# A change to a kernel

A Trainium2 kernel in raw Bass. Each change is traced through the code before it is run; then its result is given, and at the end why.

## The inputs

The reference program's inputs, by name, type and shape:

~~~text
L0_attn_x: float32 [1, 2048, 128]
L0_attn_ln1_w: float32 [128]
L0_attn_mu_r: float32 [128]
L0_attn_mu_k: float32 [128]
L0_attn_mu_v: float32 [128]
L0_attn_mu_w: float32 [128]
L0_attn_mu_g: float32 [128]
L0_attn_Wr: float32 [128, 128]
L0_attn_Wk: float32 [128, 128]
L0_attn_Wv: float32 [128, 128]
L0_attn_Wg: float32 [128, 128]
L0_attn_Wo: float32 [128, 128]
L0_attn_w0: float32 [128]
L0_attn_wA: float32 [128, 64]
L0_attn_wB: float32 [64, 128]
L0_attn_u: float32 [16, 8]
L0_attn_gn_w: float32 [16, 8]
L0_attn_gn_b: float32 [16, 8]
L0_attn_ln2_w: float32 [128]
L0_attn_ffn_w1: float32 [128, 512]
L0_attn_ffn_w2: float32 [512, 128]
L0_ffn_w_switch: float32 [128, 8]
L0_ffn_b_switch: float32 [8]
L0_ffn_w1: float32 [8, 128, 512]
L0_ffn_b1: float32 [8, 512]
L0_ffn_w2: float32 [8, 512, 128]
L0_ffn_b2: float32 [8, 128]
L0_c: float32 [1, 128]
L0_wmod: float32 [128, 768]
L1_attn_in_proj_w: float32 [512, 128]
L1_attn_conv_w: float32 [256, 1, 4]
L1_attn_conv_b: float32 [256]
L1_attn_x_proj_w: float32 [296, 256]
L1_attn_dt_proj_w: float32 [256, 8]
L1_attn_dt_proj_b: float32 [256]
L1_attn_A_log: float32 [256, 16]
L1_attn_D_param: float32 [256]
L1_attn_out_proj_w: float32 [128, 256]
L1_ffn_gate_w: float32 [16, 128]
L1_ffn_expert_bias: float32 [16]
L1_ffn_w_gate: float32 [16, 128, 128]
L1_ffn_w_up: float32 [16, 128, 128]
L1_ffn_w_down: float32 [16, 128, 128]
L1_ffn_shared_gate_w: float32 [128, 128]
L1_ffn_shared_up_w: float32 [128, 128]
L1_ffn_shared_down_w: float32 [128, 128]
L1_c: float32 [1, 128]
L1_wmod: float32 [128, 768]
~~~

## The kernel

This version passes the check below. Parts that the changes do not touch are left out, as marked.

~~~python
# ... lines 1 to 3 stand in the diff
P = 128
T = 2048
N = 512
NCH = T // N
WD_AT = 38600
ARENA_W = WD_AT + 3 * 17 * P
NT = T // P
H, DK = 16, 8
LORA = 64
F = 512
NF = F // P
E0 = 8
CAP = int(0.5 * T / E0)
EPS_LN, EPS_RMS, EPS_GN = 1e-5, 1e-6, 1e-5
GATE_FLOOR = 0.25
NS = 16
DI = 2
KC = 4
DTR = 8
E1, TOPK = 16, 8
# ... lines 24 to 45 stand in the diff
H_RING = 3
WD_PARTS, WD_STEP = 9, 6
SPLIT_AT = {18 + 4 * k: k for k in range(WD_PARTS)}
CARRY_TURNS = 2
# ... lines 50 to 52 left out
GATE_ACT = {2: ("gate", 0, 1), 3: ("gate", 1, 1), 4: ("gate", 0, 2), 6: ("gate", 1, 2), 8: ("gate", 0, 3), 10: ("gate", 1, 3),
# ... lines 54 to 57 left out
C_RING, DBU_RING, PR_RING, ST_RING = 4, 6, 2 * LAG, 8
ROUTE_SCALE = 2.826
# ... lines 60 to 67 left out
WC = {"in": 2 * DI * P, "xp": DI * (DI * P + 3 * 2 * NS + DTR), "dtp": DI * P, "out": DI * P, "gate": E1, "g_bias": NT // NCH * E1}
# ... lines 69 to 71 left out
def columns(widths):
    at, out = 0, {}
# ... lines 74 to 92 left out
def one(*steps):
    return [(s, 0) for s in steps]
def sequences():
    pe, act, dve, pool = [], [], [], []
    engines = {"pe": pe, "act": act, "dve": dve, "pool": pool}
    def add(to, *parts):
        for part in parts:
# ... lines 100 to 178 left out
    conv = lambda c, i: ([("xb1_scaled", i)] if c else []) + [(f"conv{c}_{j}", i) for j in range(KC - 1)]
# ... lines 180 to 185 left out
    add(act, [("sqE", 0)], ln_rs(0), [("sqE", 1)], ln_rs(1), xb_copy(0), [("sqE", 2)], ln_rs(2), xb_copy(1), [("sqE", 3)], ln_rs(3), one("a_exp"),
        xb_copy(2), u(0), xb_copy(3), z_silu(0), raw(0), u(1), [("gate0_tanh", 0)], raw(1), u(2), [("gate1_tanh", 0)], raw(2), u(3),
        [("bc_mid", 0)], sp(0), raw(3), [("bc_mid", 1)], sp(1), [("bc_mid", 2), ("bc_mid", 3)], sp(2), sp(3))
    add(dve, [("kept_x", 0), ("kept_x", 1)], sums(0), places(3), one("xb_zero"), [("kept_x", 2)], sums(1), norm_e(0), [("kept_x", 3)], sums(2), norm_e(1), sums(3), conv(0, 0), norm_e(2), conv(1, 0), norm_e(3),
        conv(0, 1), conv(1, 1), conv(0, 2), conv(1, 2), [("bc_r1", 0)], conv(0, 3), conv(1, 3), one("a_neg", "st_zero"), [("bc_r1", 1), ("bc_r1", 2), ("bc_r1", 3)],
# ... lines 191 to 198 stand in the diff
        mi, e = divmod(m, E1 + 1)
        if q < NQ:
            act += [(f"c_copy{n}", i), (f"dec{n}_0", i), (f"dec{n}_1", i)]
            pe += [(f"b{n}", i), (f"c{n}", i)]
            if q < LAG:
# ... lines 204 to 224 stand in the diff
        side_add("act", q)
# ... lines 226 to 233 stand in the diff
            act.append((f"h_hi{(m - 1) % (E1 + 1)}", (m - 1) // (E1 + 1)))
        if q + 1 < NQ:
            dve.append((f"dbu{(q + 1) % NS}", (q + 1) // NS))
        if q < NQ:
            dve += [(f"st{n}_0", i), (f"st{n}_1", i)]
            pool += [(f"sc{n}_0", i), (f"sc{n}_1", i)]
            if q in STEP_POOL:
                pool.append(STEP_POOL[q])
# ... lines 242 to 250 stand in the diff
            pool.append((f"h_lo{e}", mi))
            if mi and e == LAG_E + 1:
                dve.append(("x_out", mi - 1))
    dve.append(("x_out", NCH - 1))
    return {"pe": pe, "act": act, "dve": dve, "pool": pool}
SCALE_AT = NT - 5
# ... lines 257 to 264 stand in the diff
    f32r = mybir.dt.float32r
    ALU = mybir.AluOpType
    ACT = mybir.ActivationFunctionType
    AX = mybir.AxisListType.X
    SEQ = sequences()
    count = {step: (e, k + 1) for e, steps in SEQ.items() for k, step in enumerate(steps)}
    assert len(count) == sum(map(len, SEQ.values()))
# ... lines 272 to 275 left out
    wc_at, wc_n = columns(WC)
    ctx = ExitStack()
    with ctx:
        def sb(name, shape, dt=f32):
            return ctx.enter_context(nc.sbuf_tensor(name, shape, dt))
        def sem(name):
            return ctx.enter_context(nc.semaphore(name))
# ... lines 283 to 285 left out
        rows = nc.dram_tensor("weight_rows", (NCH * E1, N), f32, kind="Internal").ap()
# ... lines 287 to 294 left out
        def upto(step, i=0):
            engine, n = count[step, i]
            return finished[engine], n
        def done(step, i=0):
            engine, n = count[step, i]
            assert order[engine].pop(0) == (step, i), (step, i)
            return finished[engine], 1
# ... lines 302 to 307 left out
        X = sb("x", [P, T])
        vec = sb("vec", [P, len(VEC)])
        core = sb("core", [P, core_n])
        mod = sb("mod", [P, 12])
        mtmp = sb("mtmp", [P, 24])
        wC = sb("wC", [P, wc_n])
# ... lines 314 to 317 left out
        ABASE = sb("abase", [P, DI * NS])
# ... lines 319 to 324 left out
        ps = ctx.enter_context(nc.psum_tensor("ps", [P, 8 * N], f32))
        def col(name):
            k = VEC.index(name)
            return vec[:, k:k + 1]
        def area(at, n):
            return ARENA[:, at:at + n]
        def CORE_(name):
            a, w = core_at[name]
            return core[:, a:a + w]
        def C(name, part=slice(None)):
            a, w = cst_at[name]
            return cst[part, a:a + w]
        def W(name, part=slice(None)):
# ... lines 338 to 342 left out
        def WC_(name):
            a, w = wc_at[name]
            return wC[:, a:a + w]
        wd_flat = over_arena("wD", WD_AT, 3 * (E1 + 1) * P, f32r)
        SV = T + 1
        S = area(0, DK * SV).rearrange("p (v t) -> p v t", v=DK)
# ... lines 349 to 352 left out
        at = DK * SV
# ... lines 354 to 379 left out
        TB, HB, SLB, SCB = DEC, V, M2, K
        place_of = lambda i: PTS[(0, 1, 2, 0)[i]]
        HT = over_arena("h_turned", WD_AT, 2 * T, f32r).rearrange("p (s t) -> p s t", s=2)
        OH1 = over_arena("onehot", WD_AT + 2 * T, T, f32r).rearrange("p (s c) -> p s c", s=2)
        YB = over_arena("y", WD_AT, 2 * E0 * P, f32r).rearrange("p (s e m) -> p s e m", s=2, e=E0)
        Y32 = area(33000, 2 * P).rearrange("p (s m) -> p s m", s=2)
        at = DK * SV + 7 * T
        BUF = area(at, E0 * CAP)
        HS = area(at + 1024, 2 * N).rearrange("p (s f t) -> p s f t", s=2, f=NF)
# ... lines 389 to 401 left out
        at = wide_at
        U, Z, DTG, DU = (area(at + j * DI * T, DI * T).rearrange("p (c t) -> p c t", c=DI) for j in range(4))
# ... lines 404 to 413 left out
        PRC = ring(area(prc_at, PR_RING * N), PR_RING)
# ... lines 415 to 420 left out
        HD, TF = Z[:, 0, :], Z[:, 1, :]
        x_parts = over_arena("x_parts", wide_at, 2 * T, f32r).rearrange("p (s t) -> p s t", s=2)
        w_parts = [w.rearrange("p (k m) -> p k m", k=WM) for w in (over_arena("w_hi", whi_at, WM * P, f32r), wd_flat)]
        at = 16400 + 2 * DI * T
        HWP = over_arena("h_parts", at, 8 * N, f32r).rearrange("p (s r t) -> p s r t", s=2, r=4)
        at += DI * T
        HH, HW, SG = (ring(area(at + k * H_RING * N, n * N), n) for k, n in enumerate((H_RING, H_RING, 2)))
        assert at + (2 * H_RING + 2) * N <= wide_at + 4 * DI * T
# ... lines 429 to 440 stand in the diff
            return ps[0:rows, (4 * h + i) * N:(4 * h + i + 1) * N]
        def bank(b, lo=0, hi=P):
            return ps[lo:hi, b * N:(b + 1) * N]
        modcol = lambda layer, k: mod[:, 6 * layer + k:6 * layer + k + 1]
        SA, CA, GA, SB_, CB, GB = range(6)
        block = ctx.enter_context(nc.Block())
        def bcast(col2, e):
            return col2.unsqueeze(2).to_broadcast([P, col2.shape[1], e])
# ... lines 449 to 452 left out
        def _(sp):
# ... lines 454 to 504 left out
        def _(pe):
            mm = nc.tensor.matmul
# ... lines 507 to 520 left out
            for layer in range(2):
                for k in range(6):
                    j = 6 * layer + k
                    last = mm(ps[:, 7 * N + j:7 * N + j + 1], wmod[:, layer, k * P:(k + 1) * P],
# ... lines 525 to 542 left out
            for q in range(NR + LAG_R - 1):
                i, v = q // DK, ORDER[q % DK]
                if q < NR:
                    if q >= 4:
                        pe.wait_ge(*column("spread_copy{}" if kv_aside(q - 4) else "scan{}", q - 4))
                    for part, ready in enumerate(("v_hi", "v_lo")):
                        pe.wait_ge(*upto(ready, i))
                        last = mm(bank(4 + q % 4), spread_r[:, v * P:(v + 1) * P], ch(v_parts[:, part, :], i), start=(part == 0), stop=(part == 1))
# ... lines 551 to 601 left out
            for t in range(NT):
                pe.wait_ge(*upto("modD", t // 4))
                last = mm(ps[:, t * E0:(t + 1) * E0], HB[:, t * P:(t + 1) * P], CB_("w_switch"), start=True, stop=True)
# ... lines 605 to 607 left out
                nc.tensor.transpose(ps[:, 4 * N + t * P:4 * N + (t + 1) * P], HB[:, t * P:(t + 1) * P], CORE_("eye")).then_inc(*done("h_turn", t))
# ... lines 609 to 616 left out
            nc.tensor.transpose(bank(1, 0, NT)[:, 2 * P:3 * P], tiny(9), CORE_("eye")).then_inc(*done("slot_turn"))
            for t in range(NT):
                if t == SCALE_AT:
                    pe.wait_ge(*upto("r_scale"))
                    nc.tensor.transpose(bank(2, 0, NT)[:, 2 * P:3 * P], tiny(4), CORE_("eye")).then_inc(*done("scale_turn"))
                pe.wait_ge(*upto("onehot", t))
                pe.wait_ge(*upto("h_turned_lo", t // 4))
                for part in range(2):
                    for j in range(2):
                        last = mm(bank(3 * j), HT[:, part, t * P:(t + 1) * P], OH1[:, t % 2, j * N:(j + 1) * N],
# ... lines 627 to 631 left out
            def e_up(e):
                for f in range(NF):
                    last = mm(bank(6 + e % 2)[:, f * P:(f + 1) * P], w1B[:, e, f * P:(f + 1) * P], BUF[:, e * CAP:(e + 1) * CAP], start=True, stop=True)
# ... lines 635 to 638 left out
            for e in range(E0):
# ... lines 640 to 645 left out
                for f in range(NF):
                    last = mm(o, HS[:, e % 2, f, :], w2B[:, e, f, :], start=(f == 0), stop=(f == NF - 1))
# ... lines 648 to 651 left out
            def combine(i):
                for e in range(E0):
                    pe.wait_ge(*upto(f"place{e}", i))
                    for part in range(2):
                        last = mm(half(0, i), YB[:, part, e, :], place_of(i)[:, e, :], start=(e == 0 and part == 0), stop=(e == E0 - 1 and part == 1))
# ... lines 657 to 692 left out
            def x_proj(out, i, col0, rows, cs=range(DI)):
                for c in cs:
                    b = c * XPW + col0
                    last = mm(out, WC_("xp")[:, b:b + rows], ch(U[:, c, :], i), start=(c == 0), stop=(c == DI - 1))
# ... lines 697 to 724 left out
            def gates(q):
                for step, i in GATE_PE.get(q, ()):
                    if step[0] == "z":
                        c = int(step[1])
                        pe.wait_ge(*upto(f"gate{c}_tanh", NCH - 1))
                        if i != 2:
                            pe.wait_ge(*upto(f"z{c}_half", {3: 2, 1: 3}[i]))
                        a = wc_at["in"][0] + DI * P
                        mm(bank(2 + c), wC[:, a + c * P:a + (c + 1) * P], ch(HC, i), start=True, stop=True).then_inc(*done(step, i))
                        continue
                    c = int(step[4])
                    split = (f"gate{c}a", i) in halves
                    cs = range(DI) if not split else range(1) if step[-1] == "a" else range(1, DI)
                    if 0 in cs and i > 1:
                        pe.wait_ge(*upto(f"gate{c}_tanh", i - 1))
                    x_proj(bank(2 + c), i, c * P, P, cs).then_inc(*done(step, i))
# ... lines 741 to 754 stand in the diff
                    pe.wait_ge(*upto(f"gated_{c}", i))
# ... lines 756 to 788 stand in the diff
                        pe.wait_ge(*upto(*wait_lo))
                    r = mm(out, w_parts[wp][:, k, :], x[xp], start=start and (wp, xp) == (0, 0), stop=stop and last)
                return r
# ... lines 792 to 804 stand in the diff
                if m == 0:
                    pe.wait_ge(*upto(f"dbu{NS - 1}", NCH - 1))
                elif m == 1:
# ... lines 808 to 816 stand in the diff
                if n == 0:
                    pe.wait_ge(*upto("bc_lo", i))
                for kind, b, last_use, row in ("b", 4, "dbu{}", n), ("c", 5, "c_copy{}", NS + n):
                    if q:
                        pe.wait_ge(*turn(last_use, q - 1))
                    mm(bank(b), sel[:, row, :], BC[:, i * N:(i + 1) * N], start=True, stop=True).then_inc(*done(f"{kind}{n}", i))
                if q >= LAG:
# ... lines 824 to 835 stand in the diff
        def _(act):
            A = nc.scalar.activation
            def square_of(step, src, dst, waits, i):
# ... lines 839 to 844 left out
            def rsqrt_of(k, h, buf, eps, waits, i):
                for w in waits:
                    act.wait_ge(*upto(w, i))
                A(ch(buf, i), half(h, i), ACT.Ln, bias=eps).then_inc(*done(f"ln{k}", i))
# ... lines 849 to 961 left out
            def e_relu(e):
# ... lines 963 to 965 left out
                for f in range(NF):
                    last = A(HS[:, e % 2, f, :], bank(6 + e % 2)[:, f * P:(f + 1) * P], ACT.Relu, bias=expert_b1(e, f))
# ... lines 968 to 1046 left out
            def sq_f(i):
                act.wait_ge(*upto("centreF", i))
                A(ch(TF, i), bank(2 * (i % 2) + 1), ACT.Square).then_inc(*done("sqF", i))
            def rs_f(i):
                if i in (0, NCH - 1):
                    nc.scalar.preload_act_table_set("natural_log_exp_and_others")
                act.wait_ge(*upto("varF", i))
                A(ch(TF, i), bank(2 * (i % 2)), ACT.Ln, bias=col("eps5")).then_inc(*done("lnF", i))
                act.wait_ge(*upto("lnF", i))
# ... lines 1056 to 1070 stand in the diff
                act.wait_ge(*upto(f"c{n}", i))
                if q >= C_RING:
                    act.wait_ge(*turn("sc{}_1", q - C_RING))
                A(CBR[:, q % C_RING, :], bank(5), ACT.Copy).then_inc(*done(f"c_copy{n}", i))
                for c in range(DI):
                    if q:
                        act.wait_ge(*turn(f"st{{}}_{c}", q - 1))
                    if n == 0:
                        act.wait_ge(*upto(f"dtg_{c}", i))
                    A(bank(6 + c), ch(DTG[:, c, :], i), ACT.Exp,
                      scale=ABASE[:, c * NS + n:c * NS + n + 1]).then_inc(*done(f"dec{n}_{c}", i))
            def split(k):
                act.wait_ge(wd_loaded[k], 16)
                A(w_parts[0][:, wd_part(k), :], raw_part(k), ACT.Copy).then_inc(*done("w_hi", k))
            def turned(i):
                act.wait_ge(*upto("g_turn", i))
# ... lines 1087 to 1102 stand in the diff
            nc.scalar.preload_act_table_set("silu_and_others")
            def h_hi(q):
                i, e = divmod(q, E1 + 1)
                act.wait_ge(*upto(f"hw{e}" if e < E1 else f"hh{e}", i))
                if q >= 4:
                    act.wait_ge(*expert("hd{}", q - 4))
                A(HWP[:, 0, q % 4, :], (HW if e < E1 else HH)[:, q % H_RING, :], ACT.Copy).then_inc(*done(f"h_hi{e}", i))
            for q in range(TURNS):
                i, e = divmod(q, E1 + 1)
                side_work(NQ + q)
                act.wait_ge(*upto(f"hg{e}", i))
# ... lines 1114 to 1117 left out
                    h_hi(q - 1)
            h_hi(TURNS - 1)
        @block.vector
# ... lines 1121 to 1130 stand in the diff
            nc.vector.reciprocal(mtmp[:, 0:2], mtmp[:, 2:4]).then_inc(*done("c_recip"))
            dve.wait_ge(*upto("c_recip"))
            tt(mtmp[:, 4:6], mtmp[:, 0:2], vec[:, VEC.index("c0"):VEC.index("c1") + 1], ALU.mult).then_inc(*done("c_silu"))
            dve.wait_ge(*upto("mod"))
            nc.vector.tensor_copy(mod[:], ps[:, 7 * N:7 * N + 12]).then_inc(*done("mod_copy"))
# ... lines 1136 to 1140 left out
            ts(m3[:, :, 1], m3[:, :, 1], 1.0, None, ALU.add).then_inc(*done("mod_ca"))
            ts(g3, m3[:, :, 2], 0.0, None, ALU.is_ge).then_inc(*done("mod_sign"))
            dve.wait_ge(*upto("mod_sign"))
            ts(s3, g3, 2.0, -1.0, ALU.mult, ALU.add).then_inc(*done("mod_sign2"))
# ... lines 1145 to 1294 left out
            def e_relu(e):
# ... lines 1296 to 1298 left out
                for f in range(NF):
                    last = ts(HS[:, e % 2, f, :], bank(6 + e % 2)[:, f * P:(f + 1) * P], expert_b1(e, f), 0.0, ALU.add, ALU.max)
# ... lines 1301 to 1375 left out
            for c in range(DI):
                dve.wait_ge(*upto(f"sp_{c}", 0))
                stt(ch(DTG[:, c, :], 0), ch(DTG[:, c, :], 0), 2.0, step_size(c, 0), ALU.add, ALU.mult).then_inc(*done(f"dtg_{c}", 0))
            def dbu(q):
                i, n = divmod(q, NS)
# ... lines 1381 to 1383 left out
                if q >= DBU_RING // DI:
                    dve.wait_ge(*turn("st{}_1", q - DBU_RING // DI))
                a = (DI * q) % DBU_RING
                tt(DBU[:, a:a + DI, :], bank(4).unsqueeze(1).to_broadcast([P, DI, N]), DU[:, :, i * N:(i + 1) * N],
                   ALU.mult).then_inc(*done(f"dbu{n}", i))
            def x_mamba(i):
                dve.wait_ge(*upto("m_out", i))
                stt(ch(X, i), bank(2 * (i % 2)), modcol(1, GA), ch(X, i), ALU.mult, ALU.add).then_inc(*done("x_mamba", i))
# ... lines 1392 to 1400 stand in the diff
                for c in range(DI):
                    k = 2 * n + c
                    dve.wait_ge(*upto(f"dec{n}_{c}", i))
# ... lines 1404 to 1406 left out
                    nc.vector.tensor_tensor_scan(ST[:, k % ST_RING, :], bank(6 + c), DBU[:, (2 * q + c) % DBU_RING, :], CARRY[:, k:k + 1],
                                                 ALU.mult, ALU.add).then_inc(*done(f"st{n}_{c}", i))
            def carried(q):
# ... lines 1410 to 1451 stand in the diff
                states(q)
# ... lines 1453 to 1458 stand in the diff
                k = q % 2
                side_work(NQ + q)
                dve.wait_ge(*upto(f"silu{e}", i))
                dve.wait_ge(*upto(f"hu{e}", i))
# ... lines 1463 to 1465 left out
                tt(HH[:, h, :], bank(6 + k), SG[:, k, :], ALU.mult).then_inc(*done(f"hh{e}", i))
                if e < E1:
                    dve.wait_ge(*upto(f"hh{e}", i))
                    r = i * E1 + e
                    dve.wait_ge(row_loaded[r % W_SLOTS], 16 * (r // W_SLOTS + 1))
                    tt(HW[:, h, :], ROW[r % W_SLOTS], HH[:, h, :], ALU.mult).then_inc(*done(f"hw{e}", i))
                if i and e == LAG_E + 1:
# ... lines 1473 to 1475 left out
        def _(pool):
# ... lines 1477 to 1521 left out
            def dtg(c, i):
                pool.wait_ge(*upto(f"gate{c}_two", i))
                mul(ch(DTG[:, c, :], i), ch(DTG[:, c, :], i), step_size(c, i)).then_inc(*done(f"dtg_{c}", i))
            def du(c, i):
# ... lines 1526 to 1528 left out
                mul(ch(DU[:, c, :], i), ch(U[:, c, :], i), step_size(c, i)).then_inc(*done(f"du_{c}", i))
            def z_full(c, i):
                pool.wait_ge(*upto(f"z{c}_one", i))
                mul(ch(Z[:, c, :], i), ch(Z[:, c, :], i), ZT[c, i]).then_inc(*done(f"z{c}_full", i))
            bc_lo(0)
            for c in range(DI):
                du(c, 0)
            for i in range(1, NCH):
# ... lines 1537 to 1544 stand in the diff
                    pool.wait_ge(*upto(f"st{n}_{c}", i))
                    pool.wait_ge(*upto(f"c_copy{n}", i))
                    if q >= LAG:
                        pool.wait_ge(*turn(f"y{{}}_{c}", q - LAG))
                    mul(PRC[:, (2 * q + c) % PR_RING, :], ST[:, (2 * q + c) % ST_RING, :], CBR[:, q % C_RING, :]).then_inc(*done(f"sc{n}_{c}", i))
            def x_lo(i):
                pool.wait_ge(*upto("x_hi", i))
                nc.gpsimd.tensor_tensor(ch(x_parts[:, 1, :], i), ch(HD, i), ch(x_parts[:, 0, :], i).bitcast(f32), ALU.subtract).then_inc(*done("x_lo", i))
            def split(k):
                pool.wait_ge(*upto("w_hi", k))
                nc.gpsimd.tensor_tensor(w_parts[1][:, wd_part(k), :], raw_part(k), w_parts[0][:, wd_part(k), :].bitcast(f32),
                                        ALU.subtract).then_inc(*done("w_lo", k))
            def carry(q):
# ... lines 1558 to 1567 stand in the diff
                times_c(q)
                if q in STEP_POOL:
                    name, i = STEP_POOL[q]
# ... lines 1571 to 1576 left out
                side_work(q)
            for q in range(TURNS):
                i, e = divmod(q, E1 + 1)
                side_work(NQ + q)
# ... lines 1581 to 1586 left out
def kernel(**inputs):
# ... lines 1588 to 1611 left out
    dtp = np.zeros((P, DI * P), np.float32)
    dtp[BC3:BC3 + DTR] = M["dt_proj_w"].T
    wc = {"in": M["in_proj_w"].T, "xp": xp, "dtp": dtp, "out": M["out_proj_w"].T.reshape(DI, P, P).transpose(1, 0, 2).reshape(P, -1),
          "gate": F1["gate_w"].T, "g_bias": np.broadcast_to(np.tile(F1["expert_bias"], NT // NCH), (P, NT // NCH * E1))}
    wC = np.concatenate([wc[n] for n in WC], 1)
# ... lines 1617 to 1619 left out
    for c in range(DI):
        part = slice(c * P, (c + 1) * P)
# ... lines 1622 to 1625 left out
    eye = np.eye(P, dtype=np.float32)
# ... lines 1627 to 1639 left out
    core = np.concatenate([c[n].astype(np.float32) for n in CORE], 1)
# ... lines 1641 to 1656 left out
    for name, v in arrays.items():
        arrays[name] = v = np.ascontiguousarray(v)
        aps.append(nc.dram_tensor(f"in_{name}", v.shape, mybir.dt.from_np(v.dtype), kind="ExternalInput").ap())
# ... lines 1660 to 1663 left out
~~~

## The check

Each version is built for the chip and then run in the instruction-level simulator with its race detector on. The run must end, and the outputs must be finite and agree with the reference within bounds. A version can fail by a data race, a semaphore race, a deadlock, NaN or inf, wrong values, a read of memory that it has not written, or a refusal by the build. The simulator fills memory that was never written with NaN and refuses most reads of bytes that still belong to an earlier tile.

## Change 1, to the kernel above

~~~diff
--- before.py
+++ after.py
@@ -1,3 +1,4 @@
+import itertools
 from contextlib import ExitStack
 import concourse.bass as bass
 from concourse import mybir
@@ -24,22 +25,34 @@
 NQ = NCH * NS
 TURNS = NCH * (E1 + 1)
 LAG = 4
-SIDE = {"pe": {9: ["m_out"], 11: ["centreF"], 13: ["varF"], 15: ["g_router"]},
-        "act": {11: ["sqF"], 12: ["lnF", "rsF"], 14: ["g_act", "x_hi"]},
-        "dve": {4: ["skip_0", "skip_1"], 8: ["x_mamba"], 12: ["normF", "modF"]},
-        "pool": {5: ["gated_0", "gated_1"], 15: ["x_lo"]}}
-LAST_SIDE = {"pe": {10: ["m_out"], 13: ["centreF"], 16: ["varF"], 19: ["g_router"]},
-             "act": {14: ["sqF"], 17: ["lnF", "rsF"], 20: ["g_act", "x_hi"]},
-             "dve": {4: ["skip_0", "skip_1"], 11: ["x_mamba"], 18: ["normF", "modF"]},
-             "pool": {5: ["gated_0", "gated_1"], 21: ["x_lo"]}}
-def side_steps(engine, q):
-    return [(list(table[engine]).index(q - (i + 1) * NS), i) for i in range(NCH)
-            for table in (SIDE if i < NCH - 1 else LAST_SIDE,) if q - (i + 1) * NS in table[engine]]
-def side_names(engine, k, i):
-    return list((SIDE if i < NCH - 1 else LAST_SIDE)[engine].values())[k]
-GATE_AT = {start + k: (i, k) for i, start in enumerate((34, NQ + 5, NQ + 10, NQ + 22)) for k in range(4)}
-TURN_AT = {48: 0, NQ + 11: 1, NQ + 16: 2, NQ + 29: 3}
-TURN_BANK = (2, 1, 1, 1)
+LAST = NCH - 1
+SIDE_STEPS = {"y_copy": ["y_copy_0", "y_copy_1"], "gated": ["gated_0", "gated_1"], "rsF": ["lnF", "rsF"], "diag": ["diag_0", "diag_1"], "turned": ["g_turned"]}
+def chain(engine, names, first=NS):
+    return [((i + 1) * first + at, name, i) for i in range(LAST) for at, name in names if (engine, name, i) not in (("pe", "g_router", 1), ("act", "g_act", 1))]
+def by_turn(*parts):
+    table = {}
+    for q, name, i in sorted(itertools.chain(*parts), key=lambda item: item[0]):
+        table.setdefault(q, []).append((name, i))
+    return table
+SIDE_AT = {
+    "pe": by_turn(chain("pe", [(6, "m_out"), (8, "centreF"), (10, "varF"), (13, "g_router")]),
+                  [(62, "g_router", 1), (47, "g_turn", 0), (NQ + 9, "g_turn", 1), (NQ + 15, "g_turn", 2), (NQ + 28, "g_turn", LAST)],
+                  [(NQ + 8, "m_out", LAST), (NQ + 11, "centreF", LAST), (NQ + 13, "varF", LAST), (NQ + 17, "g_router", LAST)]),
+    "act": by_turn([(1, "diag", 0)], chain("act", [(3, "y_copy"), (6, "gam"), (8, "sqF"), (10, "rsF"), (11, "modF"), (12, "x_hi"), (13, "g_act")]),
+                   [(63, "g_act", 1), (48, "turned", 0), (NQ + 10, "turned", 1), (NQ + 16, "turned", 2), (NQ + 29, "turned", LAST)],
+                   [(NQ + 11, "sqF", LAST), (NQ + 14, "rsF", LAST), (NQ + 16, "modF", LAST), (NQ + 18, "g_act", LAST), (NQ + 19, "x_hi", LAST)]),
+    "dve": by_turn(chain("dve", [(9, "normF")]), [(NQ + 5, "gated", LAST), (NQ + 9, "x_mamba", LAST), (NQ + 15, "normF", LAST)],
+                   [(start + k // pace, f"gating{k}", i) for i, (start, pace) in enumerate(((28, 1), (NQ + 1, 4), (NQ + 6, 1), (NQ + 20, 1))) for k in range(4)]),
+    "pool": by_turn(chain("pool", [(2, "gated"), (7, "x_mamba"), (12, "x_lo")]), [(NQ + 20, "x_lo", LAST)]),
+}
+def side_names(name, i):
+    if name.startswith("gating"):
+        return G_LAST if name[-1] == "0" and i == LAST else G_STEPS[int(name[-1])]
+    if name == "g_act" and i < LAST:
+        return ["g_act", "g_one"]
+    return SIDE_STEPS.get(name, [name])
+TURN_BANK = (2, 3, 1, 1)
+GATE_BANK = (1, 0, 1, 3)
 TAKEN = -2.7182817e38
 LAG_E = 3
 W_SLOTS = 8
@@ -191,8 +204,11 @@
         [("dtg_0", 0), ("dtg_1", 0), ("dbu0", 0)])
     add(pool, each_chunk("x_moe"), [("bc_lo", 0), ("du_0", 0), ("du_1", 0), ("bc_lo", 1), ("bc_lo", 2), ("bc_lo", 3)])
     def side_add(engine, q):
-        for k, j in side_steps(engine, q):
-            engines[engine].extend((step, j) for step in side_names(engine, k, j))
+        for name, j in SIDE_AT[engine].get(q, ()):
+            engines[engine].extend((step, j) for step in side_names(name, j))
+    def y_names(q):
+        j, y = divmod(q - LAG, NS)
+        return ([(f"Du{c}", j) for c in range(DI)] if y == 0 else []) + [(f"y{y}_{c}", j) for c in range(DI)]
     for q in range(NQ + TURNS + LAG_E):
         i, n = divmod(q, NS)
         m = q - NQ
@@ -204,21 +220,18 @@
                 pe += GATE_PE.get(q, [])
         else:
             side_add("pe", q)
-            if q in TURN_AT:
-                pe.append(("g_turn", TURN_AT[q]))
-            if m < TURNS:
-                pe += [(f"hg{e}", mi), (f"hu{e}", mi)]
-        if LAG <= q < NQ + LAG:
-            y = (q - LAG) % NS
-            pe += [(f"y{y}_0", (q - LAG) // NS), (f"y{y}_1", (q - LAG) // NS)]
+            if 0 < m < TURNS:
+                pe += ([(f"hg{e}", mi)] if m > 1 else []) + [(f"hu{e}", mi)]
+        if m == 0:
+            pe += [("hg0", 0)] + y_names(q) + [("hg1", 0)] + y_names(q + 1) + [("hu0", 0)]
+        elif LAG <= q < NQ + LAG - 1:
+            pe += y_names(q + (m > 0))
         if m >= LAG_E:
             pe.append((f"hd{(m - LAG_E) % (E1 + 1)}", (m - LAG_E) // (E1 + 1)))
         if LAG <= q and q in GATE_PE:
             pe += GATE_PE[q]
         if q < NQ:
             side_add("pe", q)
-            if q in TURN_AT:
-                pe.append(("g_turn", TURN_AT[q]))
         if q in GATE_ACT:
             kind, c, j = GATE_ACT[q]
             act += [(f"gate{c}_tanh", j), (f"gate{c}_two", j)] if kind == "gate" else [(f"z{c}_tanh", j), (f"z{c}_half", j), (f"z{c}_one", j)]
@@ -226,8 +239,6 @@
         if q in SPLIT_AT:
             act.append(("w_hi", SPLIT_AT[q]))
             pool.append(("w_lo", SPLIT_AT[q]))
-        if q - 1 in TURN_AT:
-            act.append(("g_turned", TURN_AT[q - 1]))
         if 0 <= m < TURNS:
             act.append((f"silu{e}", mi))
         if 1 <= m <= TURNS:
@@ -242,9 +253,6 @@
             if n % CARRY_TURNS == CARRY_TURNS - 1:
                 pool.append((f"carry{n // CARRY_TURNS}", i))
         side_add("dve", q)
-        if q in GATE_AT:
-            j, part = GATE_AT[q]
-            dve += [(step, j) for step in G_STEPS[part] if step != "g_score" or j < NCH - 1]
         side_add("pool", q)
         if 0 <= m < TURNS:
             dve += [(f"hh{e}", mi)] + ([(f"hw{e}", mi)] if e < E1 else [])
@@ -257,8 +265,9 @@
 RELU_DVE = (3, 6)
 R_STEPS = ["r_logit", "r_max", "r_hit", "r_rank", "r_best", "r_oh", "r_shift", "r_base", "r_cum", "r_pos", "r_own", "r_place", "r_slot", "r_kept"]
 SCALE_STEPS = {3: "r_sum", 4: "r_recip", 5: "r_prob", 6: "r_pmax", 7: "r_precip", 8: "r_scale"}
-G_STEPS = [["g_one", "g_score"], ["g_sel"] + [f"g_top{t}" for t in range(NT // NCH)], [f"g_taken{t}" for t in range(NT // NCH)],
+G_STEPS = [["g_score"], ["g_sel"] + [f"g_top{t}" for t in range(NT // NCH)], [f"g_taken{t}" for t in range(NT // NCH)],
            ["g_pick", "g_total", "g_inv", "g_w"]]
+G_LAST = ["g_half"]
 def build(nc, X_in, vec_in, core_in, cst_in, wA_in, wmod_in, cstB_in, wB1_in, wB2_in, wC_in, sel_in, eyeb_in, wD_in, out):
     f32 = mybir.dt.float32
     bf16 = mybir.dt.bfloat16
@@ -429,12 +438,21 @@
         wd_part = lambda k: slice(k * WD_STEP, min((k + 1) * WD_STEP, WM))
         part_of = lambda k: k // WD_STEP
         raw_part = lambda k: WRAW[:, k % 2, 0:(wd_part(k).stop - wd_part(k).start) * P].rearrange("p (k m) -> p k m", m=P)
-        scores = lambda i, k: TF[:, i * N + k * 64:i * N + (k + 1) * 64]
+        DIAG = lambda c: wC[:, wc_at["dtp"][0] + c * P:wc_at["dtp"][0] + (c + 1) * P]
+        GAM = lambda i: ch(DTG[:, 0, :], i)
+        WEIGHT = lambda i: TF[:, i * N + 128:i * N + 192]
+        LEFT = lambda i: TF[:, i * N + 192:i * N + 256]
+        INVERSE = lambda i: TF[:, i * N + 256:i * N + 260]
+        SELECT = lambda i: TF[:, i * N + 320:i * N + 384]
         rings_at = wide_at + 4 * DI * T
         row_at = [raw_at + k * N for k in range(3)] + [rings_at + k * N for k in range(W_SLOTS - 3)]
         ROW = [area(a, N) for a in row_at]
         WT = [area(a, N)[0:E1] for a in (rings_at + (C_RING + DBU_RING) * N, prc_at, prc_at + N, prc_at + 2 * N)]
         hd_bank = lambda i: 2 * (i % 2)
+        def gate_bank(i, lo, hi):
+            return bank(GATE_BANK[i])[:, lo:hi]
+        def scores(i, k):
+            return gate_bank(i, 64 * k, 64 * (k + 1))
         def ch(buf, i, off=0):
             return buf[:, i * N + off:(i + 1) * N + off]
         def half(h, i, rows=P):
@@ -741,14 +759,19 @@
             def y_sum(q):
                 i, n = divmod(q, NS)
                 for c in range(DI):
+                    if n == 0 and i == 0:
+                        pe.wait_ge(*upto(f"diag_{c}"))
                     if n == 0 and i == 1:
                         pe.wait_ge(*upto(f"z{c}_half", 1))
-                    if n == 0 and i >= 2:
-                        pe.wait_ge(*upto("g_act", i - 2))
+                    if n == 0 and i == 2:
+                        pe.wait_ge(*upto("g_w", 0))
                     if n == 0 and i == 3:
-                        pe.wait_ge(*upto("g_turned", 0))
+                        pe.wait_ge(*(upto("normF", 1) if c else upto("g_turned", 0)))
+                    if n == 0:
+                        mm(bank(c + 2 * (i % 2)), DIAG(c), ch(U[:, c, :], i), start=True, stop=False).then_inc(*done(f"Du{c}", i))
+                for c in range(DI):
                     pe.wait_ge(*upto(f"sc{n}_{c}", i))
-                    mm(bank(c + 2 * (i % 2)), CORE_("eye"), PRC[:, (2 * q + c) % PR_RING, :], start=(n == 0), stop=(n == NS - 1)).then_inc(*done(f"y{n}_{c}", i))
+                    mm(bank(c + 2 * (i % 2)), CORE_("eye"), PRC[:, (2 * q + c) % PR_RING, :], start=False, stop=(n == NS - 1)).then_inc(*done(f"y{n}_{c}", i))
             def m_out(i):
                 a = wc_at["out"][0]
                 for c in range(DI):
@@ -756,33 +779,42 @@
                     last = mm(bank(2 * (i % 2)), wC[:, a + c * P:a + (c + 1) * P], ch(U[:, c, :], i), start=(c == 0), stop=(c == DI - 1))
                 last.then_inc(*done("m_out", i))
             def centre_f(i):
-                pe.wait_ge(*upto("x_mamba", i))
-                mm(bank(2 * (i % 2) + 1), CORE_("centre"), ch(X, i), start=True, stop=True).then_inc(*done("centreF", i))
+                b = bank(2 * (i % 2) + 1)
+                if i < LAST:
+                    pe.wait_ge(*upto("gam", i))
+                    mm(b, CORE_("centre"), ch(X, i), start=True, stop=False)
+                    mm(b, CORE_("centre"), GAM(i), start=False, stop=True).then_inc(*done("centreF", i))
+                else:
+                    pe.wait_ge(*upto("g_turned", 1))
+                    pe.wait_ge(*upto("x_mamba", i))
+                    mm(b, CORE_("centre"), ch(X, i), start=True, stop=True).then_inc(*done("centreF", i))
             def var_f(i):
                 pe.wait_ge(*upto("sqF", i))
                 mm(bank(2 * (i % 2)), CORE_("mean"), ch(TF, i), start=True, stop=True).then_inc(*done("varF", i))
             def g_router(i):
                 pe.wait_ge(*upto("modF", i))
+                if i == 1:
+                    pe.wait_ge(*upto("lnF", 2))
                 for t in range(NT // NCH):
-                    last = mm(bank(2 * (i % 2) + 1)[:, t * E1:(t + 1) * E1], HD[:, (4 * i + t) * P:(4 * i + t + 1) * P], WC_("gate"), start=True, stop=True)
+                    last = mm(scores(i, 1)[:, t * E1:(t + 1) * E1], HD[:, (4 * i + t) * P:(4 * i + t + 1) * P], WC_("gate"), start=True, stop=True)
                 last.then_inc(*done("g_router", i))
             def g_turn(i):
                 pe.wait_ge(*upto("g_w", i))
                 if i == 0:
                     pe.wait_ge(*upto("lnF", 1))
                 elif i == 1:
-                    pe.wait_ge(*upto("g_act", 2))
+                    pe.wait_ge(*upto("gated_1", LAST))
+                elif i == 2:
+                    pe.wait_ge(*upto("g_w", 1))
                 else:
                     pe.wait_ge(*upto("g_turned", i - 1))
                 for t in range(NT // NCH):
-                    last = nc.tensor.transpose(bank(TURN_BANK[i], 0, E1)[:, t * P:(t + 1) * P], scores(i, 2)[:, t * E1:(t + 1) * E1], CORE_("eye"))
+                    last = nc.tensor.transpose(bank(TURN_BANK[i], 0, E1)[:, t * P:(t + 1) * P], WEIGHT(i)[:, t * E1:(t + 1) * E1], CORE_("eye"))
                 last.then_inc(*done("g_turn", i))
-            side = (m_out, centre_f, var_f, g_router)
+            side = {"m_out": m_out, "centreF": centre_f, "varF": var_f, "g_router": g_router, "g_turn": g_turn}
             def side_work(q):
-                for k, j in side_steps("pe", q):
-                    side[k](j)
-                if q in TURN_AT:
-                    g_turn(TURN_AT[q])
+                for name, j in SIDE_AT["pe"].get(q, ()):
+                    side[name](j)
             def product(out, k, x, wait_lo, start=True, stop=True):
                 for wp, xp, last in ((0, 0, False), (1, 0, False), (0, 1, True)):
                     if last and wait_lo:
@@ -792,13 +824,12 @@
             def down(m):
                 i, e = divmod(m, E1 + 1)
                 if e == 0:
-                    pe.wait_ge(*(upto("x_out", i - 2) if i >= 2 else upto("lnF", i + 2)))
+                    pe.wait_ge(*(upto("x_out", i - 2) if i >= 2 else upto("lnF", LAST) if i else upto("g_w", 1)))
                 pe.wait_ge(*upto(f"h_hi{e}", i))
                 product(bank(hd_bank(i)), 3 * e + 2, [HWP[:, p, m % 4, :] for p in range(2)], (f"h_lo{e}", i),
                         start=(e == 0), stop=(e == E1)).then_inc(*done(f"hd{e}", i))
-            def expert_turn(m):
+            def gate_product(m):
                 i, e = divmod(m, E1 + 1)
-                x = [ch(x_parts[:, p, :], i) for p in range(2)]
                 pe.wait_ge(*upto("x_lo", i))
                 if i == 0:
                     pe.wait_ge(*upto("w_lo", part_of(3 * e + 2)))
@@ -808,9 +839,11 @@
                     pe.wait_ge(*upto(f"c_copy{NS - 1}", NCH - 1))
                 else:
                     pe.wait_ge(*expert("silu{}", m - 2))
-                product(bank(4 + m % 2), 3 * e, x, None).then_inc(*done(f"hg{e}", i))
+                product(bank(4 + m % 2), 3 * e, [ch(x_parts[:, p, :], i) for p in range(2)], None).then_inc(*done(f"hg{e}", i))
+            def up_product(m):
+                i, e = divmod(m, E1 + 1)
                 pe.wait_ge(*(expert("hh{}", m - 2) if m >= 2 else upto(f"st{NS - 1}_{m}", NCH - 1)))
-                product(bank(6 + m % 2), 3 * e + 1, x, None).then_inc(*done(f"hu{e}", i))
+                product(bank(6 + m % 2), 3 * e + 1, [ch(x_parts[:, p, :], i) for p in range(2)], None).then_inc(*done(f"hu{e}", i))
             pe.wait_ge(*upto("sp_1", NCH - 1))
             for q in range(NQ):
                 i, n = divmod(q, NS)
@@ -824,12 +857,20 @@
                     y_sum(q - LAG)
                 gates(q)
                 side_work(q)
-            for m in range(TURNS + LAG_E):
+            side_work(NQ)
+            gate_product(0)
+            y_sum(NQ - LAG)
+            gate_product(1)
+            y_sum(NQ - LAG + 1)
+            up_product(0)
+            for m in range(1, TURNS + LAG_E):
                 side_work(NQ + m)
+                if 1 < m < TURNS:
+                    gate_product(m)
                 if m < TURNS:
-                    expert_turn(m)
-                if m < LAG:
-                    y_sum(NQ + m - LAG)
+                    up_product(m)
+                if m < LAG - 1:
+                    y_sum(NQ + m + 1 - LAG)
                 if m >= LAG_E:
                     down(m - LAG_E)
         @block.scalar
@@ -1056,15 +1097,30 @@
                 A(ch(TF, i), ch(TF, i), ACT.Exp, scale=-0.5).then_inc(*done("rsF", i))
                 if i == NCH - 1:
                     nc.scalar.preload_act_table_set("silu_and_others")
+            def diag(i):
+                for c in range(DI):
+                    A(DIAG(c), CORE_("eye"), ACT.Copy, scale=col(f"D{c}")).then_inc(*done(f"diag_{c}"))
+            def y_copy(i):
+                for c in range(DI):
+                    act.wait_ge(*upto(f"y{NS - 1}_{c}", i))
+                    A(ch(U[:, c, :], i), bank(c + 2 * (i % 2)), ACT.Copy).then_inc(*done(f"y_copy_{c}", i))
+            def gam(i):
+                act.wait_ge(*upto("m_out", i))
+                A(GAM(i), bank(2 * (i % 2)), ACT.Copy, scale=modcol(1, GA)).then_inc(*done("gam", i))
+            def mod_f(i):
+                act.wait_ge(*upto("normF", i))
+                A(ch(HD, i), ch(HD, i), ACT.Identity, scale=modcol(1, CB), bias=modcol(1, SB_)).then_inc(*done("modF", i))
             def g_act(i):
                 act.wait_ge(*upto("g_router", i))
-                w = NT // NCH * E1
-                if i < NCH - 1:
-                    A(scores(i, 0), bank(2 * (i % 2) + 1)[:, 0:w], ACT.Exp, scale=-1.0).then_inc(*done("g_act", i))
+                if i < LAST:
+                    A(scores(i, 0), scores(i, 1), ACT.Exp, scale=-1.0).then_inc(*done("g_act", i))
+                    act.wait_ge(*upto("g_act", i))
+                    A(scores(i, 1), scores(i, 0), ACT.Identity, bias=col("one")).then_inc(*done("g_one", i))
                 else:
-                    A(scores(i, 0), bank(2 * (i % 2) + 1)[:, 0:w], ACT.Tanh, scale=0.5).then_inc(*done("g_act", i))
+                    A(scores(i, 0), scores(i, 1), ACT.Tanh, scale=0.5).then_inc(*done("g_act", i))
+            def x_hi(i):
+                act.wait_ge(*upto("modF", i))
                 A(ch(x_parts[:, 0, :], i), ch(HD, i), ACT.Copy).then_inc(*done("x_hi", i))
-            side = (sq_f, rs_f, g_act)
             act.wait_ge(*upto("a_neg"))
             def decays(q):
                 i, n = divmod(q, NS)
@@ -1087,16 +1143,15 @@
                 if i:
                     act.wait_ge(*upto(f"y{NS - 1}_1", NCH - 1))
                 A(WT[i], bank(TURN_BANK[i], 0, E1), ACT.Copy).then_inc(*done("g_turned", i))
+            side = {"diag": diag, "y_copy": y_copy, "gam": gam, "sqF": sq_f, "rsF": rs_f, "modF": mod_f, "g_act": g_act, "x_hi": x_hi, "turned": turned}
             def side_work(q):
                 if q in GATE_ACT:
                     kind, c, i = GATE_ACT[q]
                     (gate_tanh if kind == "gate" else z_parts)(c, i)
-                for k, j in side_steps("act", q):
-                    side[k](j)
+                for name, j in SIDE_AT["act"].get(q, ()):
+                    side[name](j)
                 if q in SPLIT_AT:
                     split(SPLIT_AT[q])
-                if q - 1 in TURN_AT:
-                    turned(TURN_AT[q - 1])
             for q in range(NQ):
                 decays(q)
                 side_work(q)
@@ -1121,10 +1176,6 @@
         def _(dve):
             tt, ts, stt = nc.vector.tensor_tensor, nc.vector.tensor_scalar, nc.vector.scalar_tensor_tensor
             red = nc.vector.tensor_reduce
-            def skip(i):
-                for c in range(DI):
-                    dve.wait_ge(*upto(f"y{NS - 1}_{c}", i))
-                    stt(ch(U[:, c, :], i), ch(U[:, c, :], i), col(f"D{c}"), bank(c + 2 * (i % 2)), ALU.mult, ALU.add).then_inc(*done(f"skip_{c}", i))
             dve.wait_ge(*upto("c_exp"))
             ts(mtmp[:, 2:4], mtmp[:, 0:2], 1.0, None, ALU.add).then_inc(*done("c_one"))
             dve.wait_ge(*upto("c_one"))
@@ -1392,9 +1443,10 @@
             def norm_f(i):
                 dve.wait_ge(*upto("rsF", i))
                 tt(ch(HD, i), bank(2 * (i % 2) + 1), ch(TF, i), ALU.mult).then_inc(*done("normF", i))
-                dve.wait_ge(*upto("normF", i))
-                ts(ch(HD, i), ch(HD, i), modcol(1, CB), modcol(1, SB_), ALU.mult, ALU.add).then_inc(*done("modF", i))
-            side = (skip, x_mamba, norm_f)
+            def gated(i):
+                for c in range(DI):
+                    dve.wait_ge(*upto(f"y{NS - 1}_{c}", i))
+                    tt(ch(U[:, c, :], i), bank(c + 2 * (i % 2)), ch(Z[:, c, :], i), ALU.mult).then_inc(*done(f"gated_{c}", i))
             dbu(0)
             def states(q):
                 i, n = divmod(q, NS)
@@ -1410,42 +1462,39 @@
                 i, n = divmod(q, NS)
                 return upto(f"carry{n // CARRY_TURNS}", i)
             scores3 = lambda i, k: scores(i, k).rearrange("p (t e) -> p t e", e=E1)
-            best8 = lambda i: TF[:, i * N + 256:i * N + 288].rearrange("p (t k) -> p t k", k=8)
+            best8 = lambda i: TF[:, i * N + 264:i * N + 296].rearrange("p (t k) -> p t k", k=8)
             def gate_score(i):
-                dve.wait_ge(*upto("g_act", i))
-                if i < NCH - 1:
-                    ts(scores(i, 1), scores(i, 0), 1.0, None, ALU.add).then_inc(*done("g_one", i))
+                if i < LAST:
                     dve.wait_ge(*upto("g_one", i))
                     nc.vector.reciprocal(scores(i, 0), scores(i, 1)).then_inc(*done("g_score", i))
                 else:
-                    ts(scores(i, 0), scores(i, 0), 0.5, 0.5, ALU.mult, ALU.add).then_inc(*done("g_one", i))
+                    dve.wait_ge(*upto("g_act", i))
+                    ts(scores(i, 0), scores(i, 0), 0.5, 0.5, ALU.mult, ALU.add).then_inc(*done("g_half", i))
             def gate_top(i):
-                dve.wait_ge(*upto("g_score" if i < NCH - 1 else "g_one", i))
-                tt(scores(i, 2), scores(i, 0), WC_("g_bias"), ALU.add).then_inc(*done("g_sel", i))
+                dve.wait_ge(*upto("g_score" if i < LAST else "g_half", i))
+                tt(SELECT(i), scores(i, 0), WC_("g_bias"), ALU.add).then_inc(*done("g_sel", i))
                 dve.wait_ge(*upto("g_sel", i))
                 for t in range(NT // NCH):
-                    nc.vector.max(best8(i)[:, t, :], scores3(i, 2)[:, t, :]).then_inc(*done(f"g_top{t}", i))
+                    nc.vector.max(best8(i)[:, t, :], SELECT(i)[:, t * E1:(t + 1) * E1]).then_inc(*done(f"g_top{t}", i))
             def gate_taken(i):
                 for t in range(NT // NCH):
                     dve.wait_ge(*upto(f"g_top{t}", i))
-                    nc.vector.match_replace(scores3(i, 3)[:, t, :], best8(i)[:, t, :], scores3(i, 2)[:, t, :], TAKEN).then_inc(*done(f"g_taken{t}", i))
+                    nc.vector.match_replace(LEFT(i)[:, t * E1:(t + 1) * E1], best8(i)[:, t, :], SELECT(i)[:, t * E1:(t + 1) * E1], TAKEN).then_inc(*done(f"g_taken{t}", i))
             def gate_weight(i):
-                total, inverse = TF[:, i * N + 288:i * N + 292], TF[:, i * N + 292:i * N + 296]
+                total, inverse = gate_bank(i, 224, 228), INVERSE(i)
                 dve.wait_ge(*upto(f"g_taken{NT // NCH - 1}", i))
-                stt(scores(i, 1), scores(i, 3), TAKEN, scores(i, 0), ALU.is_equal, ALU.mult).then_inc(*done("g_pick", i))
+                stt(scores(i, 2), LEFT(i), TAKEN, scores(i, 0), ALU.is_equal, ALU.mult).then_inc(*done("g_pick", i))
                 dve.wait_ge(*upto("g_pick", i))
-                red(total, scores3(i, 1), AX, ALU.add).then_inc(*done("g_total", i))
+                red(total, scores3(i, 2), AX, ALU.add).then_inc(*done("g_total", i))
                 dve.wait_ge(*upto("g_total", i))
                 nc.vector.reciprocal(inverse, total).then_inc(*done("g_inv", i))
                 dve.wait_ge(*upto("g_inv", i))
-                stt(scores3(i, 2), scores3(i, 1), ROUTE_SCALE, bcast(inverse, E1), ALU.mult, ALU.mult).then_inc(*done("g_w", i))
-            gating = (gate_score, gate_top, gate_taken, gate_weight)
+                stt(WEIGHT(i).rearrange("p (t e) -> p t e", e=E1), scores3(i, 2), ROUTE_SCALE, bcast(inverse, E1), ALU.mult, ALU.mult).then_inc(*done("g_w", i))
+            side = {"normF": norm_f, "gated": gated, "x_mamba": x_mamba,
+                    "gating0": gate_score, "gating1": gate_top, "gating2": gate_taken, "gating3": gate_weight}
             def side_work(q):
-                for k, j in side_steps("dve", q):
-                    side[k](j)
-                if q in GATE_AT:
-                    i, part = GATE_AT[q]
-                    gating[part](i)
+                for name, j in SIDE_AT["dve"].get(q, ()):
+                    side[name](j)
             for q in range(NQ):
                 if q + 1 < NQ:
                     dbu(q + 1)
@@ -1453,6 +1502,7 @@
                 side_work(q)
             def x_out(i):
                 dve.wait_ge(*upto(f"hd{E1}", i))
+                dve.wait_ge(*upto("x_mamba", i))
                 stt(ch(X, i), bank(hd_bank(i)), modcol(1, GB), ch(X, i), ALU.mult, ALU.add).then_inc(*done("x_out", i))
             for q in range(TURNS):
                 i, e = divmod(q, E1 + 1)
@@ -1537,8 +1587,11 @@
                 bc_lo(i)
             def gated(i):
                 for c in range(DI):
-                    pool.wait_ge(*upto(f"skip_{c}", i))
+                    pool.wait_ge(*upto(f"y_copy_{c}", i))
                     mul(ch(U[:, c, :], i), ch(U[:, c, :], i), ch(Z[:, c, :], i)).then_inc(*done(f"gated_{c}", i))
+            def x_mamba(i):
+                pool.wait_ge(*upto("centreF", i))
+                nc.gpsimd.tensor_tensor(ch(X, i), GAM(i), ch(X, i), ALU.add).then_inc(*done("x_mamba", i))
             def times_c(q):
                 i, n = divmod(q, NS)
                 for c in range(DI):
@@ -1558,10 +1611,10 @@
                 i, n = divmod(q, NS)
                 k, w = 2 * (n + 1 - CARRY_TURNS), 2 * CARRY_TURNS
                 nc.gpsimd.tensor_copy(CARRY[:, k:k + w], ST[:, k % ST_RING:k % ST_RING + w, N - 1]).then_inc(*done(f"carry{n // CARRY_TURNS}", i))
-            side = (gated, x_lo)
+            side = {"gated": gated, "x_mamba": x_mamba, "x_lo": x_lo}
             def side_work(q):
-                for k, j in side_steps("pool", q):
-                    side[k](j)
+                for name, j in SIDE_AT["pool"].get(q, ()):
+                    side[name](j)
             for q in range(NQ):
                 if q in SPLIT_AT:
                     split(SPLIT_AT[q])
~~~

### Trace

1. Hunks, in order.
   - Header: `SIDE_AT` replaces the side tables; changes `TURN_BANK` to `(2, 3, 1, 1)` and adds `GATE_BANK = (1, 0, 1, 3)`.
   - `sequences`: side work is named, `y_names` adds `Du0/Du1`, and PE order around turn 64 changes.
   - `G_STEPS`/`G_LAST`: `g_one` moves to ACT.
   - Views: `DIAG` over wC "dtp", `GAM` over DTG, gating scores into PSUM banks 1, 0, 1, 3.
   - PE: diagonal product opens each y group; new waits in `y_sum`, `centre_f`, `g_router`, `g_turn`, `down`; `expert_turn` splits in two.
   - ACT: `diag`, `y_copy`, `gam`, `mod_f`, `g_one`, separate `x_hi`.
   - DVE: `skip` removed, `gated` for the last chunk, gating on PSUM.
   - Pool: `gated` waits `y_copy`, new `x_mamba`.

2. Do the counted orders match emission? `done` asserts each pop. At m=0 the list is `hg0`, y60, `hg1`, y61, `hu0`; the code runs `gate_product(0)`, `y_sum(NQ - LAG)`=60, `gate_product(1)`, 61, `up_product(0)`. At m=1, `y_names(q + (m > 0))` gives 62 and `y_sum(NQ + m + 1 - LAG)` gives 62; m=2 gives 63, and both stop there. Chunk starts list Du0, Du1 before the y's, as the two loops do. `rsF` expands to lnF, rsF; `g_act` to g_act, g_one except for the last chunk; `gating0` to `g_half` there. All match. Both sides walk the same `SIDE_AT`, so ties (DVE at NQ+9: x_mamba, gating3) agree.

3. `DIAG` overwrites "dtp" weights. Is PE done with them? ACT emits diag at turn 1, after `sp(3)`, which follows the step-size products of every chunk; PE also waits `sp_1, NCH - 1` before its loop. The printed gate products use `WC_("xp")`. The lines of the dtp matmul are left out, but its consumers precede. PE waits `upto(f"diag_{c}")` at turn 4. Both operands are fp32 in SBUF. Closed.

4. y accumulation: `Du` has `start=True` and writes all 512 columns, then sixteen `start=False` products. The Trainium skill says a `first_mm` clears the bank's bits on written quadrants, so any other start in that bank mid-group would spoil it. Chunk 0: banks 0/1, turns 4–19; gates use 2/3. Chunk 1: banks 2/3, turns 20–35; m_out(0), centreF(0), varF(0), router(0) use 0/1. Chunk 2: banks 0/1, turns 36–51; m_out(1), centreF(1), varF(1), g_turn(0) use 2/3. Chunk 3: banks 2/3, turns 52–66; chunk 2's side work and router(1) use 0/1. No clash.

5. Du no longer waits sc first; is each bank free? Chunk 0: b4 waits dbu3, so earlier DVE work is done, and sp has finished on ACT. Chunk 1: `z{c}_half`, 1, the last z product per the `{3: 2, 1: 3}` order. Chunk 2: `g_w`, 0, after all gating in bank 1 and long after lnF(0) read bank 0. Chunk 3: bank 2 by `g_turned`, 0; bank 3 by `normF`, 1. Closed.

6. Gating banks. Router(0), turn 29, waits modF, which waits normF, the reader of bank 1. Router(1), turn 62, bank 0, waits `lnF`, 2, the last reader of varF(2) in bank 0; the next writer, `down(0)`, waits `g_w`, 1. Router(2), turn 61, bank 1; g_turn(2) in that bank waits `g_w`, 2. Router(3), NQ+17, bank 3 after modF(3). g_turn(1) in bank 3 waits `gated_1`, LAST, and centreF(3) waits `g_turned`, 1. g_turn(3) waits `g_turned`, 2. hd for chunk 1, bank 2, waits lnF(LAST). ACT and DVE within a bank are chained by g_act, g_one, g_score. No collision is found.

7. Are the new PSUM operands legal? The Trainium skill's PSUM page allows one PSUM tensor input per VectorE instruction. `g_sel`: scores in PSUM, bias in SBUF. `g_pick`: LEFT in SBUF, scores in PSUM. `g_w`: scores in PSUM, inverse in SBUF. `gated`: bank and Z. max and match_replace work in TF. All writes are fp32. Pool's new `x_mamba` reads GAM and X, both SBUF. Scores reach column 192 and total sits at 224–228. TF regions 128–192, 192–256, 256–260, 264–296, 320–384 are disjoint. Closed.

8. GAM over DTG. Readers of DTG chunk i are the decays on ACT; m_out(i) follows gated, y15, sc15, st15, dec15, and gam waits m_out. What reuses the bytes? HWP starts at `16400 + 2 * DI * T`; if `wide_at` is 16400 (line left out), HWP row r of part 0 is GAM(r). h_hi(2) needs hw2, which follows hu0, which PE issues after y61 waits sc61. Pool ran x_mamba(2) at turn 55, before sc61, so its read is past; centreF(2) is earlier on PE. GAM is used only for i < 3. Closed for that overlap.

9. Values: centreF sums centre·X and centre·GAM before Pool adds GAM into X, and `x_mamba` waits centreF, so nothing is counted twice. The last chunk uses the old path after DVE x_mamba. Identity gives HD·CB+SB_, as before. Sigmoid is 1/(1+exp(-x)). y + D·u now comes from the diagonal. `x_out` gains a wait for the Pool-written X. Values agree.

10. U and Z lifetimes. y_copy(i) overwrites U chunk i after y15, itself after Du on PE. x_hi over U follows m_out(i), the last reader. `gated(LAST)` on DVE reads Z written by Pool: it waits y15, which waits sc63, so earlier Pool z work is ordered. Closed.

11. Deadlock? Pool turn 18 waits y_copy on ACT turn 19: decays(19) need st18, which DVE can reach, and sc15, already done; PE turn 19 gives y15. Pool turn 23 waits centreF at PE 24, needing gam at ACT 22. DVE turn 25 waits rsF at ACT 26, needing varF at PE 26 and st25; DVE issued st25 and dbu26 before its side work. DVE 28 waits g_one at ACT 29, router at PE 29, needing only dbu28 and c_copy28. At NQ, hg1 needs c_copy63, which needs sc59; hu0 needs st63_0. Neither needs a later PE step.

12. Tail: PE NQ+8 m_out needs DVE NQ+5 gated, after y63 at m=2. PE NQ+11 centreF needs DVE NQ+9 and ACT NQ+10, reached with hu8 and hg9 issued. ACT NQ+14 needs PE NQ+13, which needs ACT NQ+11. DVE NQ+15 follows ACT NQ+14; ACT NQ+16 follows DVE NQ+15; PE NQ+17 follows that. No cycle.

13. `col("one")` depends on the left-out `VEC` list; nothing printed shows it missing. Row loads on the sync queue are also left out.

14. No fault is established. The riskiest new access is the scores of chunk 1 in bank 0, between varF(2) and the first expert sum; `upto("lnF", 2)` and `upto("g_w", 1)` close both ends. The forecast is a pass, with residual risk in unprinted lines.

Verdict before the run: it passes the check (chance of passing: 82 in 100).

### Result

The version passed the check. It also gave the right result on a Trainium2 chip.

## Why change 1 passed

A near version failed with a data race:

~~~text
PsumBankConflict: PSUM bank conflict (core 0): Activation READ(ps) and the earlier PE WRITE(ps) both use PSUM bank 1, partitions 0-31, and nothing orders them: the earlier instruction is PE instruction #835 and engine Activation is only synchronized with PE instructions through #827.
Prior Instruction I-1813 :  PE Matmult out=[dt.float32@ps_set+856:[[4096, 128], [1, 16]]] in=[dt.float32@wC_set+1744:[[1824, 128], [1, 16]], dt.float32@arena_set+21392:[[38600, 128], [1, 128]]] start_tensor_calc=True stop_tensor_calc=True tile_size=(128, 128) tile_position=(0, 0)  update:S[pe_done]++1
[cut]
~~~

From that version to this one:

~~~diff
--- before.py
+++ after.py
@@ -53,5 +53,5 @@
     return SIDE_STEPS.get(name, [name])
 TURN_BANK = (2, 3, 1, 1)
-SCORES_AT = ((1, 0), (1, 232), (1, 0), (3, 0))
+GATE_BANK = (1, 0, 1, 3)
 TAKEN = -2.7182817e38
 LAG_E = 3
@@ -451,6 +451,5 @@
         hd_bank = lambda i: 2 * (i % 2)
         def gate_bank(i, lo, hi):
-            b, at = SCORES_AT[i]
-            return ps[:, b * N + at + lo:b * N + at + hi]
+            return bank(GATE_BANK[i])[:, lo:hi]
         def scores(i, k):
             return gate_bank(i, 64 * k, 64 * (k + 1))
@@ -796,5 +795,5 @@
                 pe.wait_ge(*upto("modF", i))
                 if i == 1:
-                    pe.wait_ge(*upto("normF", 2))
+                    pe.wait_ge(*upto("lnF", 2))
                 for t in range(NT // NCH):
                     last = mm(scores(i, 1)[:, t * E1:(t + 1) * E1], HD[:, (4 * i + t) * P:(4 * i + t + 1) * P], WC_("gate"), start=True, stop=True)
@@ -826,5 +825,5 @@
                 i, e = divmod(m, E1 + 1)
                 if e == 0:
-                    pe.wait_ge(*(upto("x_out", i - 2) if i >= 2 else upto("lnF", i + 2)))
+                    pe.wait_ge(*(upto("x_out", i - 2) if i >= 2 else upto("lnF", LAST) if i else upto("g_w", 1)))
                 pe.wait_ge(*upto(f"h_hi{e}", i))
                 product(bank(hd_bank(i)), 3 * e + 2, [HWP[:, p, m % 4, :] for p in range(2)], (f"h_lo{e}", i),
~~~

The place closest to breaking is the router of chunk 1, placed late at `(62, "g_router", 1)`, one turn after the router of chunk 2 (48 + 13 = 61).

In the near version both used bank 1. The message's write at `ps_set+856` is 512 + 344, and 344 = 232 + 64 + 48: the fourth product into `scores(1, 1)` under `SCORES_AT`, columns disjoint from chunk 2's. The ACT read is likely `g_act` of chunk 2, which waits only for its own `g_router`. That fits PE #827; two selection products, two y products and four router products then reach #835. PE's `normF` wait for chunk 2 did not cover that read.

The rule comes from the message and the PSUM page: two engines may not touch one bank and quadrant unordered, even at disjoint columns.

`GATE_BANK = (1, 0, 1, 3)` moves chunk 1 to bank 0. There `upto("lnF", 2)` orders the router after the last reader of chunk 2's variance, and `upto("g_w", 1)` holds `down(0)`, the next writer, until chunk 1's gating has left the bank. The simulator and the chip both passed this version.

The trace in hindsight. The forecast was right. Step 6 decided it: it places router(2) in bank 1 and router(1) in bank 0, and names both end waits, `lnF`, 2 and `g_w`, 1.

Step 11 has a false word: "router at PE 29, needing only dbu28 and c_copy28". That router also waits `modF` of chunk 0, and PE's turn 29 runs `y_sum(25)`, which waits sc25 of both halves. Both lie earlier, so no cycle follows.

Step 8 assumed `wide_at` is 16400. The message supports it: 21392 − 896 − 4096 = 16400.

Steps 3, 5 and 10 lean partly on left-out lines (step-size products, `GATE_PE`, Z's writers), and step 13 on `VEC`. The pass settles these doubts for this version.

To carry over. When side work of one chunk is delayed past that of a later chunk, compare the PSUM banks of both, not their columns, and check that a wait orders every engine's accesses at each end of the bank's use.
